# A change to a kernel

A Trainium2 kernel in raw Bass. Each change is traced through the code before it is run; then its result is given, and at the end why.

## The inputs

From the reference program:

~~~python
kernel_name = 'mk_vit_tower_cls_d1_tok_img768_r4_6041c1'
~~~

The reference program's inputs, by name, type and shape:

~~~text
x: float32 [32, 3, 112, 112]
cls_tok: float32 [1, 1, 192]
L0_tok_pl_w: float32 [192, 3, 16, 16]
L0_tok_pl_b: float32 [192]
L0_tok_pl_dw: float32 [192, 1, 3, 3]
L0_tok_pl_pw: float32 [192, 192, 1, 1]
L0_tok_pl_pwb: float32 [192]
L0_tok_pg_w1: float32 [192, 768, 1, 1]
L0_tok_pg_b1: float32 [192]
L0_tok_pg_dw: float32 [192, 1, 3, 3]
L0_tok_pg_pw: float32 [192, 192, 1, 1]
L0_tok_pg_pwb: float32 [192]
L0_tok_pg_w2: float32 [192, 192, 1, 1]
L0_tok_pg_b2: float32 [192]
L0_tok_alpha: float32 [1, 192, 1, 1]
L0_tok_f1_dw: float32 [192, 1, 3, 3]
L0_tok_f1_pw: float32 [192, 192, 1, 1]
L0_tok_f1_pwb: float32 [192]
L0_tok_f2_dw: float32 [192, 1, 3, 3]
L0_tok_f2_pw: float32 [192, 192, 1, 1]
L0_tok_f2_pwb: float32 [192]
L0_tok_f3_dw: float32 [192, 1, 3, 3]
L0_tok_f3_pw: float32 [192, 192, 1, 1]
L0_tok_f3_pwb: float32 [192]
L0_tok_ln_g: float32 [192]
L0_tok_ln_b: float32 [192]
L0_tok_cls: float32 [1, 1, 192]
L0_attn_w_qkv: float32 [192, 576]
L0_attn_w_out: float32 [192, 192]
L0_ffn_moe0_W1: float32 [192, 768]
L0_ffn_moe0_b1: float32 [768]
L0_ffn_moe0_W2: float32 [768, 192]
L0_ffn_moe0_b2: float32 [192]
L0_ffn_A1_W: float32 [5, 192, 768]
L0_ffn_A1_b: float32 [5, 768]
L0_ffn_A2_W: float32 [5, 768, 192]
L0_ffn_A2_b: float32 [5, 192]
L0_ffn_G_W: float32 [6, 192, 2]
L0_ffn_mids: int32 [64]
~~~

## The kernel

This version passes the check below. Parts that the changes do not touch are left out, as marked.

~~~python
from contextlib import ExitStack
import numpy as np
import concourse.bass as bass
from concourse import mybir
from concourse.alu_op_type import AluOpType as ALU
F32 = mybir.dt.float32
ACT = mybir.ActivationFunctionType
AXX = mybir.AxisListType.X
B, CIN, IMG, PATCH, D = 32, 3, 112, 16, 192
G = IMG // PATCH
NTOK = G * G
S = NTOK + 2
# ... lines 13 to 19 left out
HD = D // 2
NH, DH = 12, 16
HP = NH // 2
NG, GI = 8, 4
NT = B // 2
# ... lines 25 to 27 left out
HC = HID // 128
# ... lines 29 to 44 left out
def vit_tower(nc, x, plw, w1k, had, pww, vec, bcw, cst, wqk, wout, mw1, mw2, a1, a2, gw, out_main, out_cls, h2x):
    ctx = ExitStack()
    with ctx:
        def sb(name, cols, parts=128):
            return ctx.enter_context(nc.sbuf_tensor(name, [parts, cols], F32))
        def sem(name):
            return ctx.enter_context(nc.semaphore(name))
# ... lines 52 to 68 left out
        BC = sb("BC", 7 * D)
# ... lines 70 to 83 left out
        D3A = mixreg[:, 0:B * ROWS]
        D3P = mixreg[:, B * ROWS:B * ROWS + B // 2 * ROWS]
# ... lines 86 to 96 left out
        HE = [g2reg[:, i * HC * 2 * HD:(i + 1) * HC * 2 * HD].rearrange("p (c r n) -> p c r n", c=HC, r=2)
# ... lines 98 to 105 left out
        TOK = sb("TOK", 2 * 2 * 3 * B, HD)
# ... lines 107 to 109 left out
        EU = sb("EU", 4 * D, 96)
        ER = sb("ER", 4 * D, 96)
        GT = sb("GT", 64, 96)
# ... lines 113 to 125 left out
        BF3, LNG, LNB, MB2, EB3, EB4, EBK = (BC[:, i * D:(i + 1) * D] for i in range(7))
        def v(name, i=0):
            return V[:, VEC[name][0] + i:VEC[name][0] + i + 1]
        PSUM = ctx.enter_context(nc.psum_tensor("PSUM", [128, 8, 512], F32))
# ... lines 130 to 162 left out
        h2x_stored, hc_loaded, gate_done, gate_max, gate_exp, gate_dve = (
            sem("h2x_stored"), sem("hc_loaded"), sem("gate_done"), sem("gate_max"), sem("gate_exp"), sem("gate_dve"))
        e1_done, e1_read, e2_done, e_mix, cls_stored = (
            sem("e1_done"), sem("e1_read"), sem("e2_done"), sem("e_mix"), sem("cls_stored"))
# ... lines 167 to 194 left out
        def shifted(ap, dy, dx, inp):
            ys = slice(max(0, dy), G + min(0, dy)) if inp else slice(max(0, -dy), G - max(0, dy))
# ... lines 197 to 204 left out
        def bank(n, cols, parts=slice(0, 128)):
            return PSUM[parts, bank_of(n), 0:cols]
# ... lines 207 to 212 left out
        def _(sp):
# ... lines 214 to 235 left out
            with sp.Fori(0, NG - 1) as g:
# ... lines 237 to 241 left out
            for a in range(3):
                for r in range(2):
                    row = (2 * a + r - 2) % NCLS
                    sp.dma_start(HC2[B * a:B * a + B, r * D:(r + 1) * D], h2x[row, :, :, :].rearrange("e t c -> (e t) c")).then_inc(hc_loaded, 16)
            store(NG - 1)
            sp.wait_ge(e_mix, 8)
            sp.dma_start(out_cls, ER[:, 2 * D:4 * D]).then_inc(cls_stored, 16)
            sp.wait_ge(cls_stored, 16)
            sp.wait_ge(y_free, 16 * (NG + 1))
        @block.tensor
        def _(pe):
            def mm(out, lhsT, rhs, start, stop):
                return nc.tensor.matmul(out, lhsT, rhs, start=start, stop=stop)
# ... lines 255 to 259 left out
            def haar_weights():
                pe.wait_ge(ld_had, 32)
                for j, (m, c0, nco) in enumerate(((0, 0, 2), (0, 2, 1), (1, 0, 2), (1, 2, 1))):
                    for h in range(2):
                        last = mm(bank(j, nco * D), HAD[:, h, m * 128:(m + 1) * 128],
                                  W1K[:, h, c0:c0 + nco, :], h == 0, h == 1)
                    last.then_inc(acc_done, 1)
            def embed(c):
# ... lines 268 to 271 left out
                for j, w0 in enumerate((0, DA, 2 * DA)):
# ... lines 273 to 275 left out
                    for k in range(KC):
                        last = mm(bank(n + j, CT), WE[:, k, w0:w0 + 128], X[:, c, k, :], k == 0, k == KC - 1)
                    last.then_inc(acc_done, 1)
            def pointwise(layer, i):
# ... lines 280 to 282 left out
                if layer in ("loc", "g"):
                    pe.wait_ge(tap, taps_done(("dw", 2 * i + 1)))
                    b = ("loc", "g").index(layer)
                    half = slice(DB * b, DB * b + DB)
                    a_in = [DWA[:, b, 2 * i + j, :] for j in range(2)]
                    b_in = [(half, DWM[half, 2 * i + j, :]) for j in range(2)]
                else:
# ... lines 290 to 298 left out
                    b_in = [(slice(DB * j, DB * j + DB), src[DB * j:DB * j + DB, 4 + i, :]) for j in range(2)]
                for j in range(2):
                    free_bank(n + j)
                    half, rhs = b_in[j]
                    mm(bank(n + j, CT), wa[:, 0:DA], a_in[j], True, False)
                    mm(bank(n + j, CT), wb[half, 0:DA], rhs, False, True).then_inc(acc_done, 1)
                free_bank(n + 2)
                outs = [PSUM[DB * j:DB * j + DB, bank_of(n + 2), 0:CT] for j in range(2)]
                if layer in ("loc", "g"):
                    for j in range(2):
                        mm(outs[j], wa[:, DA:D], a_in[j], True, False)
                    for j in range(2):
                        half, rhs = b_in[j]
                        last = mm(outs[j], wb[half, DA:D], rhs, False, True)
                else:
                    mm(bank(n + 2, CT), wd, src[:, 4 + i, :], True, False)
                    for j in range(2):
                        last = mm(outs[j], wa[:, DA:D], a_in[j], False, True)
                last.then_inc(acc_done, 1)
            def depthwise(layer, i):
# ... lines 319 to 326 left out
                mm(acc, DG[:, layer - 1, 4, :], src, True, False)
                for j, (dy, dx) in enumerate(SHIFTS):
                    last = mm(shifted(acc, dy, dx, False), DG[:, layer - 1, (dy + 1) * 3 + dx + 1, :],
                              shifted(src, dy, dx, True), False, j == len(SHIFTS) - 1)
                last.then_inc(acc_done, 1)
            def f3_tiles(i, q):
# ... lines 333 to 338 left out
                for u in range(2):
                    t = 8 * i + 2 * q + u
                    half = slice(DB * (q // 2), DB * (q // 2) + DB)
                    at = (8 * i + 2 * (t % 4)) * ROWS
                    out = PSUM[:, bank_of(n + q), u * D:(u + 1) * D]
                    mm(out, D3A[:, 2 * t * ROWS:(2 * t + 2) * ROWS], wa, True, False)
                    last = mm(out, D3P[half, at:at + 2 * ROWS], wb[half, :], False, True)
# ... lines 346 to 362 left out
            def halves(n, cols):
                return PSUM[0:HD, n, 0:2 * cols].rearrange("p (k n) -> p k n", k=2)
# ... lines 365 to 379 left out
            def q_or_k(g, which):
# ... lines 381 to 384 left out
                for m in range(2):
                    for k in range(2):
                        last = mm(out[:, m, :], WQK[:, (k * 4 + which * 2 + m) * HD:(k * 4 + which * 2 + m + 1) * HD],
                                  XT[:, k * GI * S:(k + 1) * GI * S], k == 0, k == 1)
                last.then_inc((q_done, k_done)[which], 1)
            def kt(g):
# ... lines 391 to 393 left out
                for n in range(2):
                    for i in range(2):
                        for k in range(2):
                            last = nc.tensor.transpose(PSUM[:, 4 + n, i * D + k * HD:i * D + (k + 1) * HD],
                                                       KT2[:, k * GI + 2 * n + i, :, :], IDN[0:HD, 0:HD])
                    last.then_inc(kt_done, 1)
            def scores(g, u):
# ... lines 401 to 403 left out
                for k in range(2):
                    for e in range(2):
                        last = mm(PSUM[ROWS * e:ROWS * e + ROWS, 2 + k, 0:HP * S], QT[:, k, 2 * u + e, :],
                                  BD[:, k, 2 * u + e, :, :], True, True)
                last.then_inc(s_done, 1)
            def transpose_probs(g, u):
# ... lines 410 to 415 left out
                for a in range(HP):
                    last = nc.tensor.transpose(PSUM[:, 4 + a // 3, (a % 3) * 128:(a % 3 + 1) * 128],
                                               P[:, u, 2 * a:2 * a + 2, :], IDN)
                last.then_inc(pt_done, 1)
            def attend(g, u, ahead):
# ... lines 421 to 428 left out
                for a in range(HP):
                    for e in range(2):
                        last = mm(PSUM[ROWS * e:ROWS * e + ROWS, 0, a * 34:(a + 1) * 34],
                                  PT[:, a, ROWS * e:ROWS * e + ROWS], KV[:, 2 * u + e, 2 * a:2 * a + 2, :], True, True)
                last.then_inc(av_done, 1)
            def transpose_out(g, u, ahead):
# ... lines 435 to 438 left out
                for k in range(2):
                    last = nc.tensor.transpose(PSUM[0:HD, n, k * 128:(k + 1) * 128], OTOK[:, k * HD:(k + 1) * HD], IDN)
                last.then_inc(ot_done, 1)
            def project(g, u):
                wait(pe, ot_ready, times(g, 2, u + 1))
                if u == 1:
                    wait(pe, h2_ready, times(g, 2, 1))
                for k in range(2):
                    last = mm(PSUM[:, 1, 0:D], OT[:, k * 128:(k + 1) * 128], WOUT[:, k * D:(k + 1) * D], k == 0, k == 1)
                last.then_inc(proj_done, 1)
            def ffn_up(g, j):
                if j == 0:
                    wait(pe, x2_ready, times(g, 1, 1))
                    wait(pe, gelu_done, times(g, 3))
                elif j == 1:
                    wait(pe, y_ready, times(g, 1))
                else:
                    wait(pe, gelu_done, times(g, 3, 1))
                x2 = X2T[:, :].rearrange("p (k i j) -> p k i j", k=2, i=GI)
                for c in (2 * j, 2 * j + 1):
                    for k in range(2):
                        last = mm(PSUM[:, 6 + j % 2, (c % 2) * GI * NMAIN:(c % 2 + 1) * GI * NMAIN],
                                  MW1[:, k * HID + c * 128:k * HID + (c + 1) * 128], x2[:, k, :, 0:NMAIN],
                                  k == 0, k == 1)
                last.then_inc(f1_done, 1)
            def ffn_down(g, u):
                if u == 0:
                    wait(pe, gelu_done, times(g, 3, 3))
                for c in range(HC):
                    last = mm(PSUM[:, 7, u * D:(u + 1) * D], HIDT[:, c, 2 * u:2 * u + 2, :],
                              MW2[:, c * D:(c + 1) * D], c == 0, c == HC - 1)
                if u == 1:
                    last.then_inc(f2_done, 1)
            def body(g, ahead, ffn, down):
                scores(g, 0)
                if ahead:
                    t1(g + 1)
                if down:
                    ffn_down(g - 2, 1)
                if ffn:
                    t2(g - 1)
                else:
                    f3_tiles(NPAIR - 1, 0)
                scores(g, 1)
                if ahead:
                    q_or_k(g + 1, 0)
                if ffn:
                    ffn_up(g - 1, 0)
                    ffn_up(g - 1, 1)
                else:
                    f3_tiles(NPAIR - 1, 1)
                transpose_probs(g, 0)
                if ahead:
                    q_or_k(g + 1, 1)
                attend(g, 0, ahead)
                transpose_probs(g, 1)
                if ffn:
                    ffn_up(g - 1, 2)
                else:
                    f3_tiles(NPAIR - 1, 2)
                transpose_out(g, 0, ahead)
                attend(g, 1, ahead)
                if ahead:
                    kt(g + 1)
                project(g, 0)
                transpose_out(g, 1, ahead)
                if ffn:
                    ffn_down(g - 1, 0)
                else:
                    f3_tiles(NPAIR - 1, 3)
                project(g, 1)
            pe.wait_ge(ld_cst, 16)
            pe.wait_ge(ld_attn, 32)
            pe.wait_ge(ld_moe, 32)
            pe.wait_ge(acc_read, LAST)
            t1(0)
            q_or_k(0, 0)
            q_or_k(0, 1)
            kt(0)
            pe.wait_ge(pads_zero, 2)
            body(0, True, False, False)
            pe.wait_ge(acc_read, NUNITS)
            body(1, True, True, False)
            with pe.Fori(2, NG - 1) as g:
                body(g, True, True, True)
# ... lines 524 to 529 stand in the diff
            for r in range(2):
                for a in range(3):
                    for k in range(2):
# ... lines 533 to 540 stand in the diff
                nb = 1 + n if n < 5 else n - 4
                if n >= 5:
                    pe.wait_ge(e1_read, n - 4)
                for c in range(c0, c1):
                    for k in range(2):
                        rhs = TOKv[:, k, :, a, :] if a < 3 else TOKv[:, k, a - 3, :, :]
                        last = mm(PSUM[:, nb, (c - c0) * w:(c - c0 + 1) * w],
                                  A1[:, k, a, c * 128:(c + 1) * 128], rhs, k == 0, k == 1)
                last.then_inc(e1_done, 1)
                if n == 2:
                    ffn_down(NG - 1, 0)
                    ffn_down(NG - 1, 1)
            pe.wait_ge(ld_a2, 16)
            pe.wait_ge(e1_read, 3)
            a2v = A2[:, :].rearrange("p (c e n) -> p c e n", c=HC, e=NEXP)
            pe.wait_ge(gate_max, 1)
            for r in range(2):
                for c in range(HC):
                    last = mm(PSUM[0:96, 0, r * D:(r + 1) * D], HE[0][:, c, r, :], a2v[:, c, 3 + r, :], c == 0, c == HC - 1)
            last.then_inc(e2_done, 1)
            pe.wait_ge(e1_read, 7)
# ... lines 562 to 570 stand in the diff
                act.wait_ge(acc_done, n + 1)
            def centre_taps(b):
                for src, dst, f in batch_units(b):
                    nc.scalar.activation(dst, src, ACT.Copy, scale=v(f, 4)).then_inc(centre, 1)
            def haar_evict():
                for j, (m, c0, nco) in enumerate(((0, 0, 2), (0, 2, 1), (1, 0, 2), (1, 2, 1))):
                    read(j)
                    src = bank(j, nco * D).rearrange("p (c o) -> p c o", o=D)
                    dst = WE[:, 2 * c0 + m:2 * (c0 + nco - 1) + m + 1:2, :]
                    nc.scalar.activation(dst[:, :, DA:2 * DA], src[:, :, 0:DA], ACT.Copy)
                    nc.scalar.activation(dst[:, :, 2 * DA + DB:], src[:, :, DA:D], ACT.Copy).then_inc(acc_read, 1)
            def embed_evict(c):
                n = first_unit[("e", c)]
                for j, (dst, bias) in enumerate(((GA[:, 0, c, :], "bias_loc"), (GA[:, 1, c, :], "bias_g"),
                                                 (GM[:, c, :], "bias_mixed"))):
                    read(n + j)
                    nc.scalar.activation(dst, bank(n + j, CT), ACT.Gelu, bias=v(bias)).then_inc(acc_read, 1)
                act.wait_ge(acc_read, n + 3)
                centre_taps(("dw", c))
            def pointwise_evict(layer, i):
                n = first_unit[(layer, i)]
                for j, u in enumerate(units_of_pair(i)):
                    part = "_P" if j == 2 else "_A"
                    p = (j == 2)
                    read(n + j)
                    src = bank(n + j, CT)
                    if layer == "loc":
                        nc.scalar.activation(LOC[:, u, :], src, ACT.Identity, bias=v("plb" + part))
                        if i == 0 and j == 0:
                            act.wait_ge(gate_step, 8)
                        nc.scalar.activation(LM[:, u, :], src, ACT.Identity, bias=TH[:, 8 + p:9 + p],
                                             scale=TH[:, 4 + p:5 + p]).then_inc(acc_read, 1)
                    elif layer == "g":
                        nc.scalar.activation(G2[:, u, :], src, ACT.Gelu, bias=v("pgb" + part)).then_inc(acc_read, 1)
                    elif layer == "w2":
                        nc.scalar.activation(CUR[:, u, :], src, ACT.Copy, scale=TH[:, 2 + p:3 + p]).then_inc(acc_read, 1)
                    else:
                        nc.scalar.activation(CUR[:, u, :], src, ACT.Relu, bias=v(layer + "b" + part)).then_inc(acc_read, 1)
            def by_image(src, dst):
                s = src.rearrange("p (t i) -> p i t", i=CI)
                d = dst.rearrange("p (i r) -> p i r", r=ROWS)
                nc.scalar.activation(d[:, :, 0:NMAIN], s[:, :, 4:NTOK], ACT.Copy)
                return nc.scalar.activation(d[:, :, NMAIN:NTOK], s[:, :, 0:4], ACT.Copy)
            def d3(i):
                act.wait_ge(tap, taps_done(("f3", i)))
                act.wait_ge(d3_zero, 1)
                for j in range(2):
                    c = 2 * i + j
                    by_image(TAP[:, c, :], D3A[:, c * CI * ROWS:(c + 1) * CI * ROWS]).then_inc(d3_ready, 1)
            def depthwise_evict(layer, i):
                n = first_unit[("p%d" % layer, i)]
                read(n)
                if layer == 3:
                    act.wait_ge(d3_zero, 1)
                    by_image(bank(n, CT), D3P[:, i * CI * ROWS:(i + 1) * CI * ROWS]).then_inc(acc_read, 1)
                else:
                    nc.scalar.activation(TAP[:, 4 + i, :], bank(n, CT), ACT.Copy).then_inc(acc_read, 1)
            def f3_evict(i, q):
                n = first_unit[("f3", i)] + q
                read(n)
                nc.scalar.activation(T3[:, (4 * i + q) * 2 * D:(4 * i + q + 1) * 2 * D], bank(n, 2 * D),
                                     ACT.Copy).then_inc(acc_read, 1)
            act.wait_ge(ld_vec, 16)
            a0 = VEC["alpha_A"][0]
            nc.scalar.activation(TH[:, 0:2], V[:, a0:a0 + 2], ACT.Tanh).then_inc(tanh_done, 1)
            act.wait_ge(ld_plw, 32)
            haar_evict()
            for c in range(NCH):
                embed_evict(c)
            for i in range(NPAIR):
                pointwise_evict("loc", i)
                pointwise_evict("g", i)
                pointwise_evict("w2", i)
                act.wait_ge(fused, nfused[("w2", i)])
                centre_taps(("f1", i))
            for i in range(NPAIR):
                if on_pe(("f1", i)):
                    depthwise_evict(1, i)
                pointwise_evict("f1", i)
                act.wait_ge(acc_read, first_unit[("f1", i)] + 3)
# ... lines 651 to 664 left out
            def halves(n, cols):
                return PSUM[0:HD, n, 0:2 * cols].rearrange("p (k n) -> p k n", k=2)
            def xt(g):
                wait(act, t1_done, times(g, 1, 1))
                src = PSUM[0:HD, 1, :].rearrange("p (m j) -> p m j", j=ROWS)
                wait(act, k_done, times(g, 1))
                nc.scalar.activation(XT[:, :].rearrange("p (m j) -> p m j", j=S), src[:, :, 0:S], ACT.Copy).then_inc(xt_ready, 1)
            def x2t(g):
# ... lines 673 to 675 left out
                nc.scalar.activation(X2T[:, :], PSUM[0:HD, 0, :], ACT.Copy).then_inc(x2_ready, 1)
            def qt(g):
                wait(act, q_done, times(g, 1, 1))
                wait(act, s_done, times(g, 2))
                nc.scalar.activation(QT[:, :, :, 0:S].rearrange("p k i j -> p (k i) j"),
                                     PSUM[0:HD, 0, 0:2 * GI * S].rearrange("p (m j) -> p m j", j=S), ACT.Copy).then_inc(q_ready, 1)
            def kt2(g):
                wait(act, k_done, times(g, 1, 1))
                wait(act, kt_done, times(g, 2))
                wait(act, bd_ready, times(g, 1))
                src = PSUM[0:HD, 1, 0:2 * GI * S].rearrange("p (m o j) -> p m o j", o=1, j=S)
                nc.scalar.activation(KT2[:, :, :, 0:S], src.to_broadcast([HD, 2 * GI, 2, S]), ACT.Copy).then_inc(k_ready, 1)
            def kv(g):
                for n in range(2):
                    wait(act, kt_done, times(g, 2, n + 1))
                    wait(act, av_done, times(g, 2))
                    for r in range(2):
                        half = slice(ROWS * r, ROWS * r + ROWS)
                        for i in range(2):
                            src = PSUM[half, 4 + n, i * D:(i + 1) * D].rearrange("p (a d) -> p a d", d=2 * DH)
                            dst = KV[half, 2 * n + i, r:NH:2, 0:DH]
                            last = nc.scalar.activation(dst, src[:, :, r * DH:(r + 1) * DH], ACT.Copy)
                    last.then_inc(kv_ready, 1)
            def exps(g, u):
                wait(act, d_ready, times(g, 2, u + 1))
                nc.scalar.activation(P[:, u, :, 0:S], P[:, u, :, 0:S], ACT.Exp, scale=SCALE).then_inc(p_ready, 1)
            def probs_lo(g, u):
                wait(act, pt_done, times(g, 2, u + 1))
                wait(act, av_done, times(g, 2, u))
                nc.scalar.activation(PT[:, 0:3, :].rearrange("p a i -> p (a i)"), PSUM[:, 4, 0:384], ACT.Copy).then_inc(pt_lo, 1)
            def ot(g, u):
                wait(act, ot_done, times(g, 2, u + 1))
                wait(act, proj_done, times(g, 2, u))
                nc.scalar.activation(OT[:, :], PSUM[0:HD, 1 - u, 0:256], ACT.Copy).then_inc(ot_ready, 1)
            def gelus(g, j):
                wait(act, f1_done, times(g, 3, j + 1))
                wait(act, f2_done, times(g, 1))
                for c in (2 * j, 2 * j + 1):
                    src = PSUM[:, 6 + j % 2, (c % 2) * GI * NMAIN:(c % 2 + 1) * GI * NMAIN].rearrange("p (i j) -> p i j", j=NMAIN)
                    last = nc.scalar.activation(HIDT[:, c, :, 0:NMAIN], src, ACT.Gelu, bias=v("moe_b1", c))
                last.then_inc(gelu_done, 1)
            def load_table(function):
                nc.scalar.activation(NIL[:, 1:2], NIL[:, 0:1], function)
            def body(g, ahead, ffn):
                if ahead:
                    xt(g + 1)
                exps(g, 0)
                if ffn:
                    x2t(g - 1)
                else:
                    f3_evict(NPAIR - 1, 0)
                if ahead:
                    qt(g + 1)
                exps(g, 1)
                load_table(ACT.Gelu)
                if not ffn:
                    f3_evict(NPAIR - 1, 1)
                probs_lo(g, 0)
                if ffn:
                    gelus(g - 1, 0)
                if ahead:
                    kt2(g + 1)
                if ffn:
                    gelus(g - 1, 1)
                probs_lo(g, 1)
                if ffn:
                    gelus(g - 1, 2)
                else:
                    f3_evict(NPAIR - 1, 2)
                ot(g, 0)
                load_table(ACT.Exp)
                if ahead:
                    kv(g + 1)
                ot(g, 1)
                if not ffn:
                    f3_evict(NPAIR - 1, 3)
            act.wait_ge(pads_zero, 2)
            xt(0)
            qt(0)
            kt2(0)
            d3(1)
            kv(0)
            body(0, True, False)
            body(1, True, True)
            with act.Fori(2, NG - 1) as g:
# ... lines 761 to 768 stand in the diff
                act.wait_ge(e1_done, n + 1)
                nb = 1 + n if n < 5 else n - 4
                w = 64 if a < 3 else 96
                for c in range(c0, c1):
                    src = PSUM[:, nb, (c - c0) * w:(c - c0 + 1) * w]
                    if a < 3:
                        src = src.rearrange("p (r n) -> p r n", r=2)
                        dst = HE[0][:, c, :, B * a:B * a + B]
                    else:
# ... lines 778 to 783 stand in the diff
            def step(ins):
                steps[0] += 1
                ins.then_inc(gate_step, 1)
                dve.wait_ge(gate_step, steps[0])
            dve.sem_inc(y_free, 16)
            dve.wait_ge(tanh_done, 1)
            dve.wait_ge(ld_vec, 16)
            p0, q0 = VEC["plb_A"][0], VEC["b2_A"][0]
            step(nc.vector.tensor_scalar(TH[:, 2:4], TH[:, 0:2], 1.0, 0.5, ALU.add, ALU.mult))
            step(nc.vector.tensor_scalar(TH[:, 4:6], TH[:, 2:4], -1.0, 1.0, ALU.mult, ALU.add))
            step(nc.vector.tensor_tensor(TH[:, 6:8], TH[:, 2:4], V[:, q0:q0 + 2], ALU.mult))
            step(nc.vector.tensor_tensor(TH[:, 8:10], TH[:, 4:6], V[:, p0:p0 + 2], ALU.mult))
            step(nc.vector.tensor_tensor(TH[:, 8:10], TH[:, 8:10], TH[:, 6:8], ALU.add))
            nc.vector.memset(NIL[:, 0:1], 0.0)
            step(nc.vector.memset(NEG[:, :], -0.5))
            step(nc.vector.tensor_copy(TH[:, 0:2], TH[:, 2:4]))
            step(nc.vector.tensor_copy(TH[:, 6:8], TH[:, 4:6]))
            def taps(b, j0=0, j1=len(SHIFTS)):
                units = batch_units(b)
                before = taps_done(b) - 8 * len(units)
                if j0 == 0:
                    dve.wait_ge(centre, centres_done(b))
                for j in range(j0, j1):
                    dy, dx = SHIFTS[j]
                    for i, (src, dst, f) in enumerate(units):
                        if j:
                            dve.wait_ge(tap, before + len(units) * (j - 1) + i + 1)
                        acc = shifted(dst, dy, dx, False)
                        nc.vector.scalar_tensor_tensor(out=acc, in0=shifted(src, dy, dx, True),
                                                       scalar=v(f, (dy + 1) * 3 + dx + 1), in1=acc,
                                                       op0=ALU.mult, op1=ALU.add).then_inc(tap, 1)
            def fuse(layer, i, other):
                n = first_unit[(layer, i)]
                for j, u in enumerate(units_of_pair(i)):
                    dve.wait_ge(acc_read, n + j + 1)
                    nc.vector.tensor_tensor(CUR[:, u, :], CUR[:, u, :], other[:, u, :], ALU.add).then_inc(fused, 1)
            for c in range(NCH):
                taps(("dw", c))
            for i in range(NPAIR):
                fuse("w2", i, LM)
                taps(("f1", i))
            for i in range(NPAIR):
                taps(("f2", i))
            fuse("f2", 0, LOC)
            taps(("f3", 0))
            fuse("f2", 1, LOC)
            def wait_bn(s, value):
                wait(dve, s, value)
                if not isinstance(value, int):
                    dve.sem_inc(passed, 1)
            def statistics(i, src, u):
                nc.vector.bn_stats(ST[:, (2 * i + u) * 6:(2 * i + u + 1) * 6], src).then_inc(stats[i], 1)
            def aggregate(i, u):
                return nc.vector.bn_aggr(MV[:, (2 * i + u) * 2:(2 * i + u + 1) * 2], ST[:, (2 * i + u) * 6:(2 * i + u + 1) * 6])
            def add_eps(i, u0, n):
                var = MV[:, (2 * i + u0) * 2:(2 * i + u0 + n) * 2].rearrange("p (u m) -> p u m", m=2)[:, :, 1]
                return nc.vector.tensor_scalar(VE[:, 2 * i + u0:2 * i + u0 + n], var, EPS, None, ALU.add)
            def mean(i, u):
                return MV[:, (2 * i + u) * 2:(2 * i + u) * 2 + 1]
            def both(row):
                return row.rearrange("p (o c) -> p o c", o=1).to_broadcast([128, 2, D])
            T3B2 = T3B.rearrange("p (u c) -> p u c", u=2)
            def tokens_a(g):
                t3 = T3[:, bass.ds(times(g, 2 * D), 2 * D)].rearrange("p (u c) -> p u c", u=2)
                nc.vector.tensor_tensor(T3B2, t3, both(BF3), ALU.add).then_inc(biased, 1)
                wait_bn(biased, times(g, 1, 1))
                for u in range(2):
                    statistics(0, T3B[:, u * D:(u + 1) * D], u)
                for u in range(2):
                    wait_bn(stats[0], times(g, 2, u + 1))
                    aggregate(0, u).then_inc(meanvar[0], 1)
                wait(dve, meanvar[0], times(g, 2, 2))
                add_eps(0, 0, 2).then_inc(var_eps[0], 1)
            def tokens_b(g):
                wait(dve, rstd_masked, times(g, 1, 1))
                for u in range(2):
                    nc.vector.tensor_scalar(T3B[:, u * D:(u + 1) * D], T3B[:, u * D:(u + 1) * D], mean(0, u),
                                            RS[:, 6 + u:7 + u], ALU.subtract, ALU.mult).then_inc(norm3, 1)
                wait(dve, norm3, times(g, 2, 2))
                nc.vector.tensor_tensor(T3B2, T3B2, both(LNG), ALU.mult).then_inc(scaled, 1)
                wait(dve, scaled, times(g, 1, 1))
                h = H[:, bass.ds(times(g, 2 * D), 2 * D)]
                nc.vector.tensor_tensor(h.rearrange("p (u c) -> p u c", u=2), T3B2, both(LNB), ALU.add).then_inc(h_ready, 1)
# ... lines 867 to 875 left out
            def tokens_d(g):
                wait(dve, rstd[1], times(g, 1, 1))
                wait(dve, t1_done, times(g, 1))
                for u in range(2):
                    nc.vector.tensor_scalar(XN[:, u * D:(u + 1) * D], H[:, bass.ds(times(g, 2 * D, u * D), D)], mean(1, u),
                                            RS[:, 2 + u:3 + u], ALU.subtract, ALU.mult).then_inc(xn_ready, 1)
# ... lines 882 to 886 left out
            def block_diagonal(g, k):
# ... lines 888 to 890 left out
                for h in range(HP):
                    last = nc.vector.tensor_scalar(BD[:, k, :, h, :], KT2[:, k * GI:(k + 1) * GI, 0, 0:S],
                                                   HMASK[:, h:h + 1], None, ALU.mult)
                if k == 1:
                    last.then_inc(bd_ready, 1)
            def minus_max(g, u):
                wait(dve, s_done, times(g, 2, u + 1))
                s = PSUM[:, 2:4, 0:HP * S].rearrange("p k (h j) -> p k h j", j=S)
# ... lines 899 to 906 left out
            def probs_hi(g, u):
                wait(dve, pt_done, times(g, 2, u + 1))
                wait(dve, av_done, times(g, 2, u))
                nc.vector.tensor_copy(PT[:, 3:6, :].rearrange("p a i -> p (a i)"), PSUM[:, 5, 0:384]).then_inc(pt_hi, 1)
            def normalise(g, u):
                wait(dve, av_done, times(g, 2, u + 1))
                av = PSUM[:, 0, 0:NH * 17].rearrange("p (h d) -> p h d", d=17)
                nc.vector.reciprocal(RD[:, :], av[:, :, DH]).then_inc(rden, 1)
                wait(dve, rden, times(g, 2, u + 1))
                wait(dve, ot_done, times(g, 2, u))
                r = RD[:, :].rearrange("p (h o) -> p h o", o=1).to_broadcast([128, NH, DH])
                nc.vector.tensor_tensor(OTOK[:, :].rearrange("p (h d) -> p h d", d=DH), av[:, :, 0:DH], r, ALU.mult).then_inc(o_ready, 1)
            def residual(g, u):
                wait(dve, proj_done, times(g, 2, u + 1))
                at = bass.ds(times(g, 2 * D, u * D), D)
                nc.vector.tensor_tensor(H2[:, at], PSUM[:, 1, 0:D], H[:, at], ALU.add).then_inc(h2_ready, 1)
                wait_bn(h2_ready, times(g, 2, u + 1))
                statistics(2, H2[:, at], u)
                wait_bn(stats[2], times(g, 2, u + 1))
                aggregate(2, u).then_inc(meanvar[2], 1)
                wait(dve, meanvar[2], times(g, 2, u + 1))
                add_eps(2, u, 1).then_inc(var_eps[2], 1)
            def norm2(g, u):
                wait(dve, rstd[2], times(g, 2, u + 1))
                wait(dve, t2_done, times(g, 1))
                at = bass.ds(times(g, 2 * D, u * D), D)
                nc.vector.tensor_scalar(XN2[:, u * D:(u + 1) * D], H2[:, at], mean(2, u), RS[:, 4 + u:5 + u],
                                        ALU.subtract, ALU.mult).then_inc(xn2_ready, 1)
            def ffn_out(g):
                wait(dve, f2_done, times(g, 1, 1))
                wait(dve, h2b_ready, times(g, 1, 1))
                wait(dve, y_free, times(g, 16, 16))
                nc.vector.tensor_tensor(Y, PSUM[:, 7, 0:2 * D], H2B[:, bass.ds(times(g, 2 * D), 2 * D)], ALU.add).then_inc(y_ready, 1)
            def body(g, two_ahead, ahead, out):
                minus_max(g, 0)
                if two_ahead:
                    tokens_a(g + 2)
                minus_max(g, 1)
                if out:
                    ffn_out(g - 2)
                if two_ahead:
                    tokens_b(g + 2)
                probs_hi(g, 0)
                if two_ahead:
                    tokens_c(g + 2)
                normalise(g, 0)
                probs_hi(g, 1)
                if ahead:
                    block_diagonal(g + 1, 0)
                normalise(g, 1)
                if ahead:
                    block_diagonal(g + 1, 1)
                if two_ahead:
                    tokens_d(g + 2)
                residual(g, 0)
                residual(g, 1)
                norm2(g, 0)
                norm2(g, 1)
            dve.wait_ge(ld_bc, 16)
            dve.wait_ge(ld_cst, 16)
            taps(("f3", 1))
            dve.wait_ge(acc_read, first_unit[("f3", 0)] + 2)
            tokens_a(0)
            tokens_b(0)
            tokens_c(0)
            tokens_a(1)
            tokens_d(0)
            tokens_b(1)
            tokens_c(1)
            dve.wait_ge(pads_zero, 2)
            block_diagonal(0, 0)
            block_diagonal(0, 1)
            tokens_d(1)
            body(0, True, True, False)
            body(1, True, True, False)
            dve.wait_ge(acc_read, NUNITS)
            with dve.Fori(2, NG - 2) as g:
                body(g, True, True, True)
            body(NG - 2, False, True, True)
            body(NG - 1, False, False, True)
            ffn_out(NG - 2)
            dve.wait_ge(gate_done, 1)
            lg = PSUM[0:96, 0, 0:4].rearrange("p (r n) -> p r n", r=2)
            def pairs(at):
                return GT[:, at:at + 4].rearrange("p (r n) -> p r n", r=2)
            def one(at):
                return GT[:, at:at + 2].rearrange("p (r o) -> p r o", o=1).to_broadcast([96, 2, 2])
# ... lines 994 to 999 stand in the diff
                chain[0] += 1
                ins.then_inc(gate_dve, 1)
                dve.wait_ge(gate_dve, chain[0])
            link(nc.vector.tensor_reduce(GT[:, 8:10], pairs(4), AXX, ALU.add))
            link(nc.vector.reciprocal(GT[:, 10:12], GT[:, 8:10]))
            link(nc.vector.tensor_tensor(pairs(12), pairs(4), one(10), ALU.mult))
            link(nc.vector.tensor_reduce(GT[:, 16:18], pairs(12), AXX, ALU.min))
            link(nc.vector.tensor_tensor(pairs(20), pairs(12), one(16), ALU.is_gt))
            link(nc.vector.tensor_tensor(pairs(24), pairs(20), pairs(12), ALU.mult))
            link(nc.vector.tensor_reduce(GT[:, 28:30], pairs(24), AXX, ALU.add))
# ... lines 1010 to 1033 stand in the diff
            gp.wait_ge(ld_vec, 16)
            gp.wait_ge(ld_cst, 16)
            for k, f in enumerate(("f1_P", "f2_P", "f3_P")):
                w = V[:, VEC[f][0]:VEC[f][0] + 9].rearrange("p (t o) -> p t o", o=1).to_broadcast([128, 9, 128])
                gp.tensor_tensor(DG[:, k, :, :], IDN.rearrange("p (o n) -> p o n", o=1).to_broadcast([128, 9, 128]), w,
                                 ALU.mult).then_inc(dg_ready, 1)
            gp.wait_ge(acc_done, first_unit[("g", 1)] + 3)
            gp.memset(mixreg[:, 0:(B + B // 2) * ROWS], 0.0).then_inc(d3_zero, 1)
            gp.wait_ge(acc_done, first_unit[("w2", 1)] + 3)
            gp.wait_ge(fused, 6)
            gp.memset(QT[:, :, :, S:ROWS], 0.0)
            gp.memset(KT2[:, :, :, S:ROWS], 0.0)
            gp.memset(P[:, :, :, S:ROWS], 0.0)
            gp.memset(HIDT[:, :, :, NMAIN:ROWS], 0.0)
            gp.memset(KV, 0.0).then_inc(consts, 1)
            gp.wait_ge(consts, 1)
            for r in range(2):
                gp.memset(KV[ROWS * r:ROWS * r + ROWS, :, r:NH:2, DH:DH + 1], 1.0).then_inc(pads_zero, 1)
                gp.wait_ge(pads_zero, r + 1)
            def power(i, at, n):
                return gp.tensor_tensor(RS[:, at:at + n], VE[:, 2 * i + at % 2:2 * i + at % 2 + n],
                                        NEG[:, :].to_broadcast([128, n]), ALU.pow)
            def norms(g):
                wait(gp, var_eps[0], times(g, 1, 1))
                power(0, 0, 2).then_inc(rstd[0], 1)
                wait(gp, rstd[0], times(g, 1, 1))
                gp.tensor_tensor(RS[:, 6:8], RS[:, 0:2], PMASK.to_broadcast([128, 2]), ALU.mult).then_inc(rstd_masked, 1)
                wait(gp, var_eps[1], times(g, 1, 1))
                power(1, 2, 2).then_inc(rstd[1], 1)
            def norm2(g):
                for u in range(2):
                    wait(gp, var_eps[2], times(g, 2, u + 1))
                    gp.tensor_tensor(RS[:, 4 + u:5 + u], VE[:, 4 + u:5 + u], NEG[:, :], ALU.pow).then_inc(rstd[2], 1)
                at = bass.ds(times(g, 2 * D), 2 * D)
                gp.tensor_tensor(H2B[:, at].rearrange("p (u c) -> p u c", u=2), H2[:, at].rearrange("p (u c) -> p u c", u=2),
                                 MB2.rearrange("p (o c) -> p o c", o=1).to_broadcast([128, 2, D]), ALU.add).then_inc(h2b_ready, 1)
            def class_tokens(g):
                wait(gp, x2_ready, times(g, 1, 1))
                x2 = X2T[:, :].rearrange("p (k u e j) -> p k u e j", k=2, u=2, e=2)
                for k in range(2):
                    for r in range(2):
                        for e in range(2):
                            dst = TOKv[:, k, r, :, bass.ds(times(g, 2, 16 * e), 2)]
                            gp.tensor_copy(dst[:, 1:3, :], x2[:, k, :, e, NMAIN + r:NMAIN + 4:2].rearrange("p u a -> p a u"))
                            last = gp.tensor_copy(dst[:, 0, :], x2[:, k, :, e, NTOK + r])
                last.then_inc(tok_ready, 1)
            gp.wait_ge(ld_cst, 16)
            gp.wait_ge(ld_bc, 16)
            gp.wait_ge(gate_step, 6)
            norms(0)
            norms(1)
            def body(g, ffn, two_ahead):
                if ffn:
                    class_tokens(g - 1)
                if two_ahead:
                    norms(g + 2)
                norm2(g)
            body(0, False, True)
            with gp.Fori(1, NG - 2) as g:
                body(g, True, True)
            body(NG - 2, True, False)
            body(NG - 1, True, False)
            class_tokens(NG - 1)
def _haar():
    y, x = np.meshgrid(np.arange(PATCH), np.arange(PATCH), indexing="ij")
    m = np.ones((PIX, PATCH, PATCH), np.float32)
    for band in range(PIX):
        for level in range(4):
            d = (band >> (2 * (3 - level))) & 3
            if d & 2:
                m[band] *= 1 - 2 * ((x >> level) & 1)
            if d & 1:
                m[band] *= 1 - 2 * ((y >> level) & 1)
    return (m / 16.0).reshape(PIX, PIX).astype(np.float32)
def kernel(**inputs):
    import concourse.bacc as bacc
    from concourse.bass_utils import run_bass_kernel_spmd as run
    a = {k: np.asarray(w) for k, w in inputs.items()}
    t = {k[len("L0_tok_"):]: w for k, w in a.items() if k.startswith("L0_tok_")}
    f = {k[len("L0_ffn_"):]: w for k, w in a.items() if k.startswith("L0_ffn_")}
# ... lines 1114 to 1152 left out
    ebk = np.concatenate([wide(f["A2_b"][k], B) for k in range(3)] + [z((128 - 3 * B, D), f32)])
# ... lines 1154 to 1180 left out
    main = np.asarray(r["out_main"]).reshape(2, ROWS, NT, D)[:, :NMAIN].transpose(2, 0, 1, 3).reshape(B, NMAIN, D)
    cls = np.asarray(r["out_cls"]).reshape(3, 2, NT, 2, D).transpose(2, 1, 0, 3, 4).reshape(B, NCLS, D)
    return np.concatenate([cls, main], 1)
~~~

## The check

Each version is built for the chip and then run in the instruction-level simulator with its race detector on. The run must end, and the outputs must be finite and agree with the reference within bounds. A version can fail by a data race, a semaphore race, a deadlock, NaN or inf, wrong values, a read of memory that it has not written, or a refusal by the build. The simulator fills memory that was never written with NaN and refuses most reads of bytes that still belong to an earlier tile.

## Change 1, to the kernel above

~~~diff
--- before.py
+++ after.py
@@ -524,6 +524,9 @@
             body(NG - 1, False, True, True)
             ffn_down(NG - 2, 1)
             t2(NG - 1)
+            ffn_up(NG - 1, 0)
+            ffn_up(NG - 1, 1)
+            ffn_up(NG - 1, 2)
             pe.wait_ge(tok_ready, NG)
             pe.wait_ge(ld_gw, 16)
             gwv = GW[:, :].rearrange("p (k r a n) -> p k r a n", k=2, r=2, a=3)
@@ -533,8 +536,6 @@
                         last = mm(PSUM[B * a:B * a + B, 0, 2 * r:2 * r + 2], TOKv[:, k, r, a, :], gwv[:, k, r, a, :],
                                   k == 0, k == 1)
             last.then_inc(gate_done, 1)
-            for j in range(3):
-                ffn_up(NG - 1, j)
             pe.wait_ge(ld_a1, 16)
             for n, (a, c0, c1) in enumerate(((0, 0, 6), (1, 0, 6), (2, 0, 6), (3, 0, 3), (3, 3, 6), (4, 0, 3), (4, 3, 6))):
                 w = 64 if a < 3 else 96
@@ -562,9 +563,9 @@
             for r in range(2):
                 for c in range(HC):
                     for a in range(3):
-                        last = mm(PSUM[B * a:B * a + B, 3, r * D:(r + 1) * D], HE[1][:, c, r, B * a:B * a + B],
+                        last = mm(PSUM[B * a:B * a + B, 3 + r, 0:D], HE[1][:, c, r, B * a:B * a + B],
                                   a2v[:, c, a, :], c == 0, c == HC - 1)
-            last.then_inc(e2_done, 1)
+                last.then_inc(e2_done, 1)
         @block.scalar
         def _(act):
             def read(n, done=1):
@@ -761,8 +762,6 @@
                 body(g, True, True)
             body(NG - 1, False, True)
             x2t(NG - 1)
-            act.wait_ge(gate_max, 2)
-            nc.scalar.activation(GT[:, 4:8], GT[:, 4:8], ACT.Exp).then_inc(gate_exp, 1)
             for j in range(3):
                 gelus(NG - 1, j)
             for n, (a, c0, c1) in enumerate(((0, 0, 6), (1, 0, 6), (2, 0, 6), (3, 0, 3), (3, 3, 6), (4, 0, 3), (4, 3, 6))):
@@ -778,6 +777,8 @@
                         dst = HE[1][:, c, a - 3, :]
                     last = nc.scalar.activation(dst, src, ACT.Gelu, bias=v("exp_b1", a * HC + c))
                 last.then_inc(e1_read, 1)
+            act.wait_ge(gate_max, 2)
+            nc.scalar.activation(GT[:, 4:8], GT[:, 4:8], ACT.Exp).then_inc(gate_exp, 1)
         @block.vector
         def _(dve):
             steps = [0]
@@ -994,6 +995,7 @@
             nc.vector.tensor_reduce(GT[:, 0:2], lg, AXX, ALU.max).then_inc(gate_dve, 1)
             dve.wait_ge(gate_dve, 1)
             nc.vector.tensor_tensor(pairs(4), lg, one(0), ALU.subtract).then_inc(gate_max, 2)
+            ffn_out(NG - 1)
             dve.wait_ge(gate_exp, 1)
             chain = [1]
             def link(ins):
@@ -1010,24 +1012,24 @@
             link(nc.vector.tensor_scalar(GT[:, 30:32], GT[:, 28:30], 1e-6, None, ALU.max))
             link(nc.vector.reciprocal(GT[:, 32:34], GT[:, 30:32]))
             link(nc.vector.tensor_tensor(pairs(36), pairs(24), one(32), ALU.mult))
-            ffn_out(NG - 1)
-            dve.wait_ge(e2_done, 2)
+            dve.wait_ge(e2_done, 1)
+            for r in range(2):
+                cols = slice(r * D, (r + 1) * D)
+                nc.vector.tensor_tensor(EU[:, cols], PSUM[0:96, 0, cols], (EB3, EB4)[r][0:96, :], ALU.add).then_inc(e_mix, 1)
             dve.wait_ge(hc_loaded, 16 * NCLS)
             for r in range(2):
                 cols = slice(r * D, (r + 1) * D)
-                nc.vector.tensor_tensor(EU[:, cols], PSUM[0:96, 0, cols], (EB3, EB4)[r][0:96, :], ALU.add).then_inc(e_mix, 1)
-                nc.vector.tensor_tensor(EU[:, 2 * D + r * D:2 * D + (r + 1) * D], PSUM[0:96, 3, cols], EBK[0:96, :], ALU.add).then_inc(e_mix, 1)
-            for r in range(2):
-                cols = slice(r * D, (r + 1) * D)
-                dve.wait_ge(e_mix, 4)
+                dve.wait_ge(e_mix, 1 + r)
                 nc.vector.scalar_tensor_tensor(out=ER[:, cols], in0=EU[:, cols], scalar=GT[:, 36 + 2 * r:37 + 2 * r],
                                                in1=HC2[:, cols], op0=ALU.mult, op1=ALU.add).then_inc(e_mix, 1)
             for r in range(2):
                 cols = slice(r * D, (r + 1) * D)
-                dve.wait_ge(e_mix, 5 + r)
-                nc.vector.scalar_tensor_tensor(out=ER[:, 2 * D + r * D:2 * D + (r + 1) * D], in0=EU[:, 2 * D + r * D:2 * D + (r + 1) * D],
-                                               scalar=GT[:, 37 + 2 * r:38 + 2 * r], in1=ER[:, cols],
-                                               op0=ALU.mult, op1=ALU.add).then_inc(e_mix, 1)
+                second = slice((2 + r) * D, (3 + r) * D)
+                dve.wait_ge(e2_done, 2 + r)
+                nc.vector.tensor_tensor(EU[:, second], PSUM[0:96, 3 + r, 0:D], EBK[0:96, :], ALU.add).then_inc(e_mix, 1)
+                dve.wait_ge(e_mix, 5 + 2 * r)
+                nc.vector.scalar_tensor_tensor(out=ER[:, second], in0=EU[:, second], scalar=GT[:, 37 + 2 * r:38 + 2 * r],
+                                               in1=ER[:, cols], op0=ALU.mult, op1=ALU.add).then_inc(e_mix, 1)
         @block.gpsimd
         def _(gp):
             gp.wait_ge(acc_done, first_unit[("e", NCH - 1)] + 3)
~~~

### Trace

1. The hunks, in order.
- PE: `ffn_up(NG - 1, 0..2)` moves from after the gate matmuls to before `pe.wait_ge(tok_ready, NG)`. Banks 6, 7, bank 0 of the gate; `x2_ready`, `gelu_done`, `y_ready`, `f1_done`, `gate_done`.
- PE: the second expert stage writes `PSUM[.., 3 + r, 0:D]` (banks 3, 4), and `e2_done` is raised once per r, so it ends at 3.
- ACT: the wait on `gate_max` and the Exp on `GT[:, 4:8]` move from after `x2t(NG - 1)` to the end of the ACT stream.
- DVE: `ffn_out(NG - 1)` moves ahead of `dve.wait_ge(gate_exp, 1)`. Bank 7, `f2_done`, `h2b_ready`, `y_free`.
- DVE: the mix is split; waits on `e2_done` 1, 2, 3; `e_mix` thresholds change; EU, ER, HC2, banks 0, 3, 4.

2. PE move, numbers with NG = 8, g = 7. `times` is left out; its uses read as g·a + b. `ffn_up(7, 0)` waits `x2_ready >= 8` and `gelu_done >= 21`; j = 1 waits `y_ready >= 7`; j = 2 waits `gelu_done >= 22`. `x2t(7)` follows `t2(7)`, which PE has already issued. `y_ready` reaches 7 at `ffn_out(6)`, which stands before `dve.wait_ge(gate_done, 1)` and needs only `f2_done >= 7` from `ffn_down(6, 1)`, issued earlier. `gelu_done >= 22` comes from `gelus(7, 0)`, now directly after `x2t(7)`. With the `gate_max` wait gone from that spot, no cycle runs through `gate_done`.

3. Gate matmuls into bank 0. `x2t(7)` reads bank 0. PE waits `tok_ready >= 8`, and `class_tokens(7)` waits `x2_ready >= 8`, so the read is complete. `ffn_up(7, 0)` carries the same `x2_ready` wait directly.

4. Is there a cycle through the moved Exp? ACT reaches it after seven `e1_read` increments. Each needs `e1_done >= n + 1` from PE. In the PE loop, n = 2 is followed by `ffn_down(7, 0)`, which waits `gelu_done >= 24`; ACT delivers that before its loop. n = 5 and 6 wait `e1_read >= 1, 2`. None of this needs DVE after `gate_max`. DVE raises `gate_max` by 2, then `ffn_out(7)` waits `f2_done >= 8` (PE, after n = 2), `h2b_ready >= 8` (Pool `norm2(7)`), and `y_free >= 128`. The `y_free` count is the initial 16 plus the stores of groups 0 to 6, of which `store(6)` runs in the SP loop. `gate_exp` then arrives. The chain is acyclic.

5. GT ordering. Exp reads and writes `GT[:, 4:8]` after `gate_max >= 2`, raised by the subtract that writes `pairs(4)`. DVE reads `pairs(4)` only after `gate_exp >= 1`. `ffn_out` touches Y, bank 7 and H2B, not GT. Bank 7 is last written by `ffn_down(7, 1)`, whose last matmul raises `f2_done`; nothing later uses bank 7, since `nb` takes 1, 2, 3, 4, 5, 1, 2.

6. Banks 3 and 4 for the second stage. ACT reads bank 3 at n = 2 and bank 4 at n = 3. `pe.wait_ge(e1_read, 7)` stands before the stage and covers both. r = 0 writes bank 3 and raises `e2_done` to 2; DVE reads bank 3 after `e2_done >= 2` while PE writes bank 4, a different bank. r = 1 raises it to 3, met by `dve.wait_ge(e2_done, 2 + r)`. The Trainium skill, page "TensorE: Matmul & The Clock Gate", states that matmuls end in program order, so the counts 1, 2, 3 are unambiguous. Each a writes its own 32 partitions, one quadrant, with start at c == 0; groups in one bank do not clear each other's bits.

7. `e_mix` by hand. Two adds into `EU[:, 0:192]` and `EU[:, 192:384]` give 1, 2. r = 0 waits 1, r = 1 waits 2; the two `scalar_tensor_tensor` give 3, 4. Second loop: r = 0 add gives 5, wait 5, mix gives 6; r = 1 add gives 7, wait 7, mix gives 8. SP waits 8. All increments come from DVE alone. `ER[:, cols]` is written at counts 3, 4 and read after waits 5, 7. HC2 is read after `hc_loaded >= 16 * NCLS`, the six DMAs. `GT[:, 36:40]` is closed by the last `link`.

8. The DVE read of `PSUM[0:96, 0, cols]` after `e2_done >= 1`. PE writes bank 0 after `gate_max >= 1`, unchanged. The last matmul of that stage raises `e2_done` to 1. No later PE write lands in bank 0. ACT is finished with PSUM, as DVE has passed `gate_exp`.

9. What went with the removed ACT wait? In the earlier version `act.wait_ge(gate_max, 2)` stood before `gelus(7, j)` and before the whole expert loop. It told ACT that PE had finished the gate matmuls and that DVE and Pool had reached the tail. The ACT writes now without it are HIDT (gelus) and `HE[0]`, `HE[1]`.
- HIDT: `gelus(7, j)` waits `f2_done >= 7`, so the earlier `ffn_down` reads are complete.
- HE: each write waits `e1_done >= n + 1`, and PE raises it after the gate matmuls and after `tok_ready >= 8`. PE completion order thus carries all PE reads and Pool's `class_tokens`. HE lives in `g2reg`; which other views share that region is left out.

10. PSUM neighbours of the earlier `gelus`. ACT reads bank 6 (j = 0, 2) and bank 7 (j = 1) while PE may write the gate into bank 0 and DVE reads bank 0: different banks. Could ACT's bank 7 read meet `ffn_out(6)` on DVE? `ffn_up(7, 1)` waits `y_ready >= 7` before it writes, and `gelus(7, 1)` waits `f1_done >= 23`. Could it meet `ffn_out(7)`? That waits `f2_done >= 8`, which follows `gelu_done >= 24`.

11. Does `gate_max` reach the expert loop elsewhere? PE n = 0 writes bank 1, last read by DVE `residual(7, 1)`; `t2(7)` depends on `norm2(7, ·)`, which follows it, though the waits of `t2` are left out. Banks 2 to 5 were last read in `body(7)` before that point. PE never waited on `gate_max` there, so this order does not change.

12. Y in the moved `ffn_out(7)`. Its write waits `y_free >= 128`, the completed store of group 6. SP loads HC2, then `store(7)`, then waits `e_mix >= 8`; an earlier `y_ready` only relaxes this.

13. Weighing. No cycle, no count mismatch and no bank overlap appears in the printed lines. The riskiest new access is the DVE read of bank 3 while PE writes bank 4, closed by `dve.wait_ge(e2_done, 2 + r)` together with `pe.wait_ge(e1_read, 7)`. The residual risk is an alias of `g2reg` or HIDT in the omitted allocation lines that the removed `gate_max` wait used to cover. The forecast is a pass.

Verdict before the run: it passes the check (chance of passing: 82 in 100).

### Result

The version passed the check.

## Why change 1 passed

A near version failed with a data race:

~~~text
PsumBankConflict: PSUM bank conflict (core 0): DVE READ(PSUM) and the earlier PE WRITE(PSUM) both use PSUM bank 3, partitions 0-31, and nothing orders them: the earlier instruction is PE instruction #1143 and engine DVE is only synchronized with PE instructions through #1133.
Prior Instruction I-1119 :  PE Matmult out=[dt.float32@PSUM_set+1728:[[4096, 32], [1, 192]]] in=[dt.float32@A2_set+2880:[[5760, 128], [1, 192]], dt.float32@g2reg_set+1824:[[2352, 128], [1, 32]]] start_tensor_calc=False stop_tensor_calc=False tile_size=(128, 32) tile_position=(0, 0) 
[cut]
~~~

From that version to this one:

~~~diff
--- before.py
+++ after.py
@@ -564,5 +564,5 @@
                 for c in range(HC):
                     for a in range(3):
-                        last = mm(PSUM[B * a:B * a + B, 3, r * D:(r + 1) * D], HE[1][:, c, r, B * a:B * a + B],
+                        last = mm(PSUM[B * a:B * a + B, 3 + r, 0:D], HE[1][:, c, r, B * a:B * a + B],
                                   a2v[:, c, a, :], c == 0, c == HC - 1)
                 last.then_inc(e2_done, 1)
@@ -1027,5 +1027,5 @@
                 second = slice((2 + r) * D, (3 + r) * D)
                 dve.wait_ge(e2_done, 2 + r)
-                nc.vector.tensor_tensor(EU[:, second], PSUM[0:96, 3, cols], EBK[0:96, :], ALU.add).then_inc(e_mix, 1)
+                nc.vector.tensor_tensor(EU[:, second], PSUM[0:96, 3 + r, 0:D], EBK[0:96, :], ALU.add).then_inc(e_mix, 1)
                 dve.wait_ge(e_mix, 5 + 2 * r)
                 nc.vector.scalar_tensor_tensor(out=ER[:, second], in0=EU[:, second], scalar=GT[:, 37 + 2 * r:38 + 2 * r],
~~~

The change makes DVE read the second expert stage half by half: `last.then_inc(e2_done, 1)` now fires once per r, and DVE reads after `dve.wait_ge(e2_done, 2 + r)`. At `e2_done` = 2 only the r = 0 matmuls are complete, and PE goes straight on to r = 1. This holds because the halves go to different banks, `PSUM[B * a:B * a + B, 3 + r, 0:D]`: DVE reads bank 3 while PE writes bank 4. `pe.wait_ge(e1_read, 7)` keeps both writes behind ACT's reads of those banks.

The near version kept both halves in bank 3, at `r * D:(r + 1) * D`. Its message names a PE matmul at offset 1728 = 3 × 512 + 192, the r = 1 columns of bank 3, partitions 0-31, against a DVE read of that bank, the r = 0 add, although its columns 0:192 are disjoint. The operand offsets place the matmul at r = 1, c = 3, a = 0, the tenth of that half, and #1143 is ten after #1133, the last PE instruction with which DVE is synchronized.

The rule comes from the Trainium skill, page "PSUM — Partial Sum Buffer": two engines on one bank and quadrant at once collide even at different addresses. The message applies the same rule. The original kernel also shared bank 3, but there one increment after both halves and `dve.wait_ge(e2_done, 2)` kept DVE out until PE had finished.

The trace in hindsight. The forecast was right. Step 6 decided it: "DVE reads bank 3 after `e2_done >= 2` while PE writes bank 4, a different bank", the place where the near version failed. The `e_mix` counts of step 7 (1 to 8) and the thresholds 21, 22, 23, 24 and 128 recount correctly. One statement is false: step 2 says that `ffn_out(6)` "needs only `f2_done >= 7`", but it also waits `h2b_ready >= 7` and `y_free >= 112`; the run ended, so these waits close no cycle. Step 2 inferred `times` from its uses; step 4 assumed the unprinted waits of `store`; step 9 rested on the unprinted views of `g2reg`; step 11 on the unprinted waits of `t2`. The pass settles, for the simulator only, that no alias of `g2reg` or HIDT depended on the removed `gate_max` wait; a chip run is not run.

To carry over. When one completion increment after a matmul stage is split so that another engine reads the first part early, check that the part being read and the part PE is still writing do not share a PSUM bank and quadrant; disjoint columns of one bank are not enough.
